# A change to a kernel

A Trainium2 kernel in raw Bass for eight cores. Each change is traced through the code before it is run; then its result is given, and at the end why.

## The inputs

From the reference program:

~~~python
kernel_name = 'mk_vit_tower_d2_tok_img1024_r4_b74220'
~~~

The reference program's inputs, by name, type and shape, before any split over the cores:

~~~text
x: float32 [16, 3, 96, 96]
L0_tok_W1: float32 [768, 256]
L0_tok_b1: float32 [256]
L0_tok_W2: float32 [256, 256]
L0_tok_b2: float32 [256]
L0_attn_qkv_w: float32 [256, 768]
L0_attn_qkv_b: float32 [768]
L0_attn_out_w: float32 [256, 256]
L0_attn_out_b: float32 [256]
L0_attn_w1: float32 [256, 1024]
L0_attn_b1: float32 [1024]
L0_attn_w2: float32 [1024, 256]
L0_attn_b2: float32 [256]
L0_attn_g1: float32 [256]
L0_attn_be1: float32 [256]
L0_attn_g2: float32 [256]
L0_attn_be2: float32 [256]
L0_ffn_shared_up: float32 [2, 128, 256]
L0_ffn_shared_down: float32 [2, 256, 128]
L0_ffn_routed_up: float32 [16, 128, 256]
L0_ffn_routed_down: float32 [16, 256, 128]
L0_ffn_router_w: float32 [16, 256]
L1_attn_Wq: float32 [256, 256]
L1_attn_bq: float32 [256]
L1_attn_Wk: float32 [256, 256]
L1_attn_bk: float32 [256]
L1_attn_Wv: float32 [256, 256]
L1_attn_bv: float32 [256]
L1_attn_Wo: float32 [256, 256]
L1_attn_bo: float32 [256]
L1_ffn_in_proj_w: float32 [4, 768, 256]
L1_ffn_in_proj_b: float32 [4, 768]
L1_ffn_out_proj_w: float32 [4, 256, 256]
L1_ffn_out_proj_b: float32 [4, 256]
L1_ffn_ln1_w: float32 [4, 256]
L1_ffn_ln1_b: float32 [4, 256]
L1_ffn_lin1_w: float32 [4, 1024, 256]
L1_ffn_lin1_b: float32 [4, 1024]
L1_ffn_lin2_w: float32 [4, 256, 1024]
L1_ffn_lin2_b: float32 [4, 256]
L1_ffn_ln2_w: float32 [4, 256]
L1_ffn_ln2_b: float32 [4, 256]
L1_ffn_gate_w: float32 [4, 256]
L1_ffn_gate_b: float32 [4]
~~~

## The kernel

This version passes the check below. Parts that the changes do not touch are left out, as marked.

~~~python
from contextlib import ExitStack
import numpy as np
import concourse.bass as bass
from concourse import mybir
F32 = mybir.dt.float32
ALU = mybir.AluOpType
ACT = mybir.ActivationFunctionType
AX = mybir.AxisListType
P = 128
CORES = 8
IMAGES = 16
IMG = IMAGES // CORES
TOK = 36
T = IMG * TOK
D = 256
C = D // P
HEADS = 16
HD = D // HEADS
PATCH = 768
KP = PATCH // P
# ... lines 21 to 24 left out
BANK = 512
SHARED, ROUTED, TOPK = 2, 16, 4
MOE = SHARED + ROUTED
EXPERTS, TOP2 = 4, 2
LN_EPS = 1e-5
# ... lines 30 to 35 stand in the diff
STACK = max(STACKS)
# ... lines 37 to 43 stand in the diff
def bias_columns():
    names = [("tok_b1", C), ("g1", C), ("be1", C), ("g2", C), ("be2", C), ("l0_b1", FB)]
    for e in range(EXPERTS):
        names += [(f"e{e}_bq", C), (f"e{e}_bk", C), (f"e{e}_bv", C), (f"e{e}_b1", FB),
                  (f"e{e}_g1", C), (f"e{e}_be1", C)]
    at, out = 0, {}
    for name, n in names:
# ... lines 51 to 57 stand in the diff
    for name, n in ROWS.items():
        out[name] = slice(at, at + n)
        at += n
    return out, at
def weight_pieces():
    pieces = [(f"tok_w1{k}", KP // W1_PARTS * D) for k in range(W1_PARTS)]
    pieces += [("tok_w2", C * D), ("l0_qkv", C * 3 * D), ("l0_out", C * D),
# ... lines 65 to 71 stand in the diff
    for name, n in pieces:
        source[name] = slice(at, at + n)
        at += n
    last = f"e{EXPERTS - 1}_qkv"
    held = source[last].start
    for name, n in pieces:
        s = source[name]
# ... lines 79 to 103 stand in the diff
    k[:, K_IDENT:K_IDENT + P] = np.eye(P)
    k[:, K_BLOCK:K_BLOCK + P] = p[:, None] // HD == p[None] // HD
    k[:, K_BLOCK + P:K_HALF] = p[:, None] // HD == np.arange(HC)[None]
    k[:, K_HALF:K_STACK] = p[:, None] // HD % HB == np.arange(HB)[None]
# ... lines 108 to 128 stand in the diff
    source, place, weight_columns, held = weight_pieces()
    with ExitStack() as ctx:
        def sb(name, shape):
            return ctx.enter_context(nc.sbuf_tensor(name, shape, F32))
        def sem(name):
            return ctx.enter_context(nc.semaphore(name))
        a_bank = [ctx.enter_context(nc.psum_tensor(f"a_bank{i}", [P, BANK], F32)) for i in range(3)]
        s_bank = ctx.enter_context(nc.psum_tensor("s_bank", [P, 2, BANK], F32))
        a_bank += [s_bank[:, 0], s_bank[:, 1]]
        f_bank = [ctx.enter_context(nc.psum_tensor(f"f_bank{i}", [P, BANK], F32)) for i in range(3)]
        w = sb("w", [P, held])
        kc = sb("kc", [P, K_SHAPE])
        bias = sb("bias", [P, nbias])
        row = sb("row", [P, nrows])
        first_row = sb("first_row", [P, P])
        zeros = sb("zeros", [P, P])
# ... lines 145 to 156 left out
        xt = sb("xt", [P, C, T])
# ... lines 158 to 162 left out
        def part(partitions, *shape):
            at = taken[0]
            taken[0] = at + int(np.prod(shape))
            assert taken[0] <= HEADS ** 3
            names = "abcd"[:len(shape)]
            return scratch[0:partitions, at:taken[0]].rearrange(
                f"p ({' '.join(names)}) -> p {' '.join(names)}", **dict(zip(names[1:], shape[1:])))
        xp = part(P, KP, T)
        qk_e = part(T, 2 * D)
        qk_pos = part(T, 2 * D)
        vx = part(T, C, IMG, P + HC)
        kv = part(P, C, IMG, P + HC)
        y = part(PADDED, D)
        act_t = scratch[:, 0:MOE * T].rearrange("p (e t) -> p e t", t=T)
        probs = sb("probs", [T, ROUTED])
        gates = sb("gates", [T, ROUTED])
        pick = sb("pick", [T, 4, ROUTED])
# ... lines 180 to 197 stand in the diff
        v_stack = part(STACK * TOK, IMG, D)
        ex = part(PADDED, HEADS, TOK)
        pt = part(STACK * TOK, len(STACKS), PADDED)
# ... lines 201 to 209 left out
        def early_part(*shape):
            nonlocal early
            at, early = early, early + int(np.prod(shape))
# ... lines 213 to 216 left out
        def late_part(*shape, partitions=T):
            nonlocal late
            at, late = late, late + int(np.prod(shape))
            assert late <= late_end
            names = "abc"[:len(shape)]
            return w[0:partitions, at:late].rearrange(
                f"p ({' '.join(names)}) -> p {' '.join(names)}", **dict(zip(names[1:], shape[1:])))
# ... lines 224 to 226 left out
        x1_b = [late_part(D) for _ in range(2)]
        kx.append(late_part(C, HB, T, partitions=P))
        attn_sum = late_part(D)
# ... lines 230 to 237 stand in the diff
        on = sb("on", [PADDED, D])
        ot = sb("ot", [P, C, T])
        x1 = sb("x1", [P, C, T])
        acc = sb("acc", [T, D])
        w_dma = {name: sem(f"{name}_dma") for name in source}
        patch_dma, ident_dma, shape_dma, bias_dma, row_dma, gates_dma = (
            sem(n) for n in ("patch_dma", "ident_dma", "shape_dma", "bias_dma", "row_dma", "gates_dma"))
        zeros_set, row_zero = sem("zeros_set"), sem("row_zero")
        first_row_zero, first_row_set = sem("first_row_zero"), sem("first_row_set")
        norm_centred, norm_ready, norm_ready_act = sem("norm_centred"), sem("norm_ready"), sem("norm_ready_act")
        norm_t_full, norm_t_ready = sem("norm_t_full"), sem("norm_t_ready")
        sum_full = sem("sum_full")
        up_full, hid_ready = sem("up_full"), sem("hid_ready")
        var_ready, rstd_ready = sem("var_ready"), sem("rstd_ready")
        residual_ready = sem("residual_ready")
        half_set, dve_step = sem("half_set"), sem("dve_step")
        tok_full, tok_ready = sem("tok_full"), sem("tok_ready")
        ones_set = sem("ones_set")
        qk_full, v_full = sem("qk_full"), sem("v_full")
        elu_exp, elu_ready = sem("elu_exp"), sem("elu_ready")
        vx_ready, q_t_full, q_t_ready = sem("vx_ready"), sem("q_t_full"), sem("q_t_ready")
        kv_full, kv_ready, y_full, y_ready = sem("kv_full"), sem("kv_ready"), sem("y_full"), sem("y_ready")
        y_t_full, y_t_ready = sem("y_t_full"), sem("y_t_ready")
# ... lines 261 to 272 stand in the diff
        means_ready, logits_full, gate_in, gate_exp, gate_ready = (
            sem(n) for n in ("means_ready", "logits_full", "gate_in", "gate_exp", "gate_ready"))
        gate_t_full, gate_t_ready, base_full, base_ready = (
            sem(n) for n in ("gate_t_full", "gate_t_ready", "base_full", "base_ready"))
        ek_full, eq_full, ev_full, ev_ready = (sem(n) for n in ("ek_full", "eq_full", "ev_full", "ev_ready"))
        ev_copied, ev_dma = sem("ev_copied"), sem("ev_dma")
        q_ready, k_ready = sem("q_ready"), sem("k_ready")
        first_v_full = sem("first_v_full")
        scores_full, scores_in, exp_ready, p_t_full, p_t_ready = (
            sem(n) for n in ("scores_full", "scores_in", "exp_ready", "p_t_full", "p_t_ready"))
        o_full, o_ready, o_t_full, o_t_ready = (sem(n) for n in ("o_full", "o_ready", "o_t_full", "o_t_ready"))
        attn_full, z1_ready, z1_t_full, x1_ready, x1_b_ready = (
            sem(n) for n in ("attn_full", "z1_ready", "z1_t_full", "x1_ready", "x1_b_ready"))
        eup_full, relu_ready = sem("eup_full"), sem("relu_ready")
        gain2_gated, ffn_full, ffn_taken, ffn_centred, acc_ready, out_dma = (
            sem(n) for n in ("gain2_gated", "ffn_full", "ffn_taken", "ffn_centred", "acc_ready", "out_dma"))
        block = ctx.enter_context(nc.Block())
        def weight(name, k, n, cols):
            at = place[name].start + k * n
            return w[:, at + cols.start:at + cols.stop]
        def bc(name, c):
            at = bcol[name][0] + c
            return bias[:, at:at + 1]
        def ident(r, n):
            return kc[r.start:r.stop, K_IDENT + r.start:K_IDENT + r.start + n]
# ... lines 298 to 308 left out
        def routed_place(r):
            if r < ROUTED - 2:
                return [a_bank[0], a_bank[4], a_bank[1], a_bank[3]][r // 2 % 4][0:T, D * (r % 2):D * (r % 2 + 1)]
            return [a_bank[3], f_bank[0]][r - (ROUTED - 2)][0:T, 0:D]
# ... lines 313 to 315 left out
        class Tally:
            def __init__(self, eng):
                self.eng, self.n = eng, {}
# ... lines 319 to 329 stand in the diff
        rstd_of_ffn = [first_root + n for n in (2, 4, 6, 7)]
        @block.sync
        def _(sp):
            def load(name):
# ... lines 334 to 344 left out
            sp.dma_start(kc[:, K_IDENT:K_BLOCK], constants[:, K_IDENT:K_BLOCK]).then_inc(ident_dma, 16)
            for _ in range(2):
                load(next(names))
            sp.dma_start(kc[:, K_BLOCK:], constants[:, K_BLOCK:]).then_inc(shape_dma, 16)
# ... lines 349 to 368 left out
        def _(pool):
            t = Tally(pool)
            def root(n=0):
                t.more(var_ready)
                nc.gpsimd.tensor_tensor(rstd[:, n:n + 1], var_eps[:, n:n + 1], minus_half[:], ALU.pow
                                        ).then_inc(rstd_ready, 1)
            nc.gpsimd.memset(row[:], 0.0).then_inc(row_zero, 1)
            nc.gpsimd.memset(first_row[:], 0.0).then_inc(first_row_zero, 1)
            pool.wait_ge(first_row_zero, 1)
# ... lines 378 to 383 stand in the diff
            root(1)
            pool.wait_ge(shape_dma, 16)
            for i in range(IMG):
                for c in range(C):
                    nc.gpsimd.tensor_copy(vx[:, c, i, P:], kc[tokens, K_IMAGE + i:K_IMAGE + i + 1]
# ... lines 389 to 403 stand in the diff
            pool.wait_ge(norm_ready, 5)
            pool.wait_ge(norm_ready_act, 5)
            for e in range(EXPERTS):
                nc.gpsimd.tensor_tensor(x_ob[:, e], z[:], out_b[:, e], ALU.add).then_inc(x_ob_ready, 1)
            def residual1(e):
                pool.wait_ge(z1_ready, e + 1)
                nc.gpsimd.tensor_tensor(x1_b[e % 2], z[:], gain1[:, e], ALU.mult).then_inc(x1_gained, 1)
                pool.wait_ge(x1_gained, e + 1)
                pool.wait_ge(bias1_ready, 1)
                nc.gpsimd.tensor_tensor(x1_b[e % 2], x1_b[e % 2], bias1[:, e], ALU.add).then_inc(x1_b_ready, 1)
# ... lines 414 to 431 left out
        def _(pe):
            t = Tally(pe)
            def wait_weight(name):
                pe.wait_ge(w_dma[name], 16)
            def project(o, lhs, name, n, cols, kn=C, start=True, stop=True):
                for k in range(kn):
                    last = nc.tensor.matmul(o, lhs[:, k], weight(name, k, n, cols),
                                            start=start and k == 0, stop=stop and k == kn - 1)
                return last
# ... lines 441 to 444 left out
            def stay_warm(o, wait):
                for _ in range(WARM[wait]):
                    nc.tensor.matmul(o[:, 0:P], zeros[:], zeros[:], start=True, stop=True)
            def add_bias(o, name, cols=slice(None)):
                return nc.tensor.matmul(o, first_row[:, 0:o.shape[0]], row[:, rowat[name]][:, cols], start=True, stop=False)
# ... lines 450 to 561 left out
            def moe_up(e, then=None):
                g, j = divmod(e, PER_BANK)
                _, n = UP_GROUPS[g]
# ... lines 565 to 575 left out
            def moe_down(e, c):
# ... lines 577 to 596 left out
                elif r >= 0 and (r % 2 or r == ROUTED - 2):
# ... lines 598 to 601 left out
            for e in range(MOE):
                if e + ahead < MOE:
                    moe_up(e + ahead, e)
                else:
# ... lines 606 to 685 stand in the diff
            t.more(norm_t_ready, C)
            def project_k(e, c):
                wait_weight(f"e{e}_qkv")
# ... lines 689 to 692 left out
                for k in range(C):
                    last = nc.tensor.matmul(k_place(e)[:, T * c:T * (c + 1)],
                                            weight(f"e{e}_qkv", k, 3 * D, slice(D + P * c, D + P * (c + 1))), xt[:, k],
# ... lines 696 to 719 left out
            def project_v(e):
# ... lines 721 to 725 left out
                project(v_place(e), xt, f"e{e}_qkv", 3 * D, slice(2 * D, 3 * D)).then_inc(ev_full, 1)
            def scores(e):
# ... lines 728 to 903 left out
        def _(act_e):
# ... lines 905 to 910 left out
            act_e.dma_start(row[0:1], rows.unsqueeze(0)).then_inc(row_dma, 16)
            def features(o, c):
                return o[:, T * c:T * (c + 1)]
            def scale_chunk():
                t.more(norm_centred)
                act_e.wait_ge(rstd_ready, rstd_of_norm[t.n[norm_centred.name] - 1])
                a.activation(z[:, P:], centred[:, P:], ACT.Identity, scale=rstd[:, 0:1]).then_inc(norm_ready_act, 1)
            def norm_taken(g=None, b=None):
                scale_chunk()
                t.more(norm_t_full)
                if g:
                    a.activation(xt[:, 0], features(a_bank[1], 0), ACT.Identity, scale=bc(g, 0), bias=bc(b, 0)
                                 ).then_inc(norm_t_ready, 1)
                else:
                    a.activation(xt[:, 0], features(a_bank[1], 0), ACT.Copy).then_inc(norm_t_ready, 1)
                t.more(norm_t_full)
            act_e.wait_ge(bias_dma, 16)
            for c in range(C):
                act_e.wait_ge(tok_full, c + 1)
                a.activation(xt[:, c], [a_bank[1], a_bank[0]][c][:, 0:T], ACT.Silu, bias=bc("tok_b1", c)).then_inc(tok_ready, 1)
            norm_taken("g1", "be1")
            nc.scalar.preload_act_table_set("exp_and_others")
            for n, j in enumerate((1, 0)):
                f, bank = slice(D * j, D * (j + 1)), [a_bank[0], f_bank[1]][j][0:T, 0:D]
                act_e.wait_ge(qk_full, n + 1)
                a.activation(qk_e[:, f], bank, ACT.Exp).then_inc(elu_exp, 1)
                a.activation(qk_pos[:, f], bank, ACT.Relu).then_inc(elu_exp, 1)
            act_e.wait_ge(q_t_full, 1)
            a.activation(xt[:].rearrange("p c t -> p (c t)"), a_bank[1][:, 0:C * T], ACT.Copy).then_inc(q_t_ready, 1)
            act_e.wait_ge(y_t_full, 1)
            y_t = a_bank[1][:, 0:C * PADDED].rearrange("p (c r) -> p c r", c=C)
            for i in range(IMG):
                a.activation(xt[:, :, toks_of[i]], y_t[:, :, rows_of[i]], ACT.Copy).then_inc(y_t_ready, 1)
            norm_taken("g2", "be2")
            nc.scalar.preload_act_table_set("gelu_and_others")
            for j in range(FB):
                act_e.wait_ge(up_full, j + 1)
                a.activation(hid[:, j], ffn_bank[j % len(ffn_bank)][:, 0:T], ACT.Gelu, bias=bc("l0_b1", j)).then_inc(hid_ready, 1)
            nc.scalar.preload_act_table_set("exp_and_others")
            norm_taken()
            act_e.wait_ge(router_in, 1)
            a.activation(probs[:], a_bank[3][0:T, 0:ROUTED], ACT.Exp, bias=lim[:, 0:1]).then_inc(router_exp, 1)
            for g in range(MOE // 2):
                act_e.wait_ge(moe_up_full, g + 1)
                a.activation(act_t[:, 2 * g:2 * g + 2].rearrange("p e t -> p (e t)"), f_bank[g % 3][:, 0:2 * T], ACT.Gelu
# ... lines 956 to 979 stand in the diff
                if e == 0:
                    act_e.wait_ge(pads_zero, 2)
                for c in range(C):
                    a.activation(qt[:, e, c, 0:T], features(q_place(e), c), ACT.Identity, bias=bc(f"e{e}_bq", c)
                                 ).then_inc(q_ready, 1)
            def exponentials(e):
                act_e.wait_ge(scores_in, e + 1)
                a.activation(ex[:], ex[:], ACT.Exp, scale=HD ** -0.5).then_inc(exp_ready, 1)
            def probs_t(e):
                act_e.wait_ge(p_t_full, 2 * e + 1)
                a.activation(pt[:, 0:4].rearrange("p g q -> p (g q)"), a_bank[0][0:STACK * TOK, 0:4 * PADDED], ACT.Copy
                             ).then_inc(p_t_ready, 1)
                act_e.wait_ge(p_t_full, 2 * e + 2)
# ... lines 993 to 995 left out
            def outputs_t(e):
                act_e.wait_ge(o_t_full, e + 1)
                for c in range(C):
                    o_t = a_bank[1][:, PADDED * c:PADDED * c + ROW * IMG].rearrange("p (i r) -> p i r", r=ROW)[:, :, 0:TOK]
                    a.activation(ot[:, c].rearrange("p (i t) -> p i t", t=TOK), o_t, ACT.Identity,
                                 bias=bc(f"e{e}_bv", c)).then_inc(o_t_ready, 1)
            def affine1(e):
                act_e.wait_ge(z1_t_full, e + 1)
                for c in range(C):
                    a.activation(x1[:, c], features(a_bank[0], c), ACT.Identity, scale=bc(f"e{e}_g1", c),
                                 bias=bc(f"e{e}_be1", c)).then_inc(x1_ready, 1)
            def copy_v(e):
                act_e.wait_ge(ev_full, e)
                if e > 2:
                    act_e.wait_ge(ev_dma, 16 * IMG * STACK * (e - 2))
                a.activation(v_tok[e % 2], v_place(e), ACT.Copy).then_inc(ev_copied, 1)
            def relu(e, j):
                act_e.wait_ge(eup_full, FB * e + j + 1)
                a.activation(hid[:, j], up_place(j), ACT.Relu, bias=bc(f"e{e}_b1", j)).then_inc(relu_ready, 1)
# ... lines 1015 to 1020 left out
            act_e.wait_ge(gate_in, 1)
            a.activation(gw[:], gw[:], ACT.Exp).then_inc(gate_exp, 1)
# ... lines 1023 to 1053 left out
        def _(dve):
# ... lines 1055 to 1057 left out
            def step(ins):
                done[0] += 1
                ins.then_inc(dve_step, 1)
                dve.wait_ge(dve_step, done[0])
# ... lines 1062 to 1125 left out
            v.tensor_tensor(y.rearrange("p (c s d) -> p c s d", c=C, d=HD),
                            o[:, :, 0:P].rearrange("p c (s d) -> p c s d", d=HD),
                            d2.unsqueeze(3).to_broadcast([PADDED, C, HC, HD]), ALU.mult).then_inc(y_ready, 1)
# ... lines 1129 to 1131 left out
            v.tensor_tensor(h[:], h[:], total, ALU.add).then_inc(residual_ready, 1)
# ... lines 1133 to 1136 left out
            v.tensor_copy(h[:], total).then_inc(residual_ready, 1)
            norm_taken()
            dve.wait_ge(router_full, 1)
            v.tensor_reduce(lim[:], a_bank[3][0:T, 0:ROUTED], AX.X, ALU.max, negate=True).then_inc(router_in, 1)
# ... lines 1141 to 1149 left out
            for r in range(ROUTED):
                if r < ROUTED - 1:
                    dve.wait_ge(routed_full, min(r // 2 + 1, ROUTED // 2 - 1) + (r == ROUTED - 2))
                else:
                    t.more(sum_full)
                if r:
                    dve.wait_ge(routed_summed, r)
                v.scalar_tensor_tensor(h[:], routed_place(r), gates[:, r:r + 1], h[:], ALU.mult, ALU.add
                                       ).then_inc(residual_ready if r == ROUTED - 1 else routed_summed, 1)
            dve.wait_ge(residual_ready, 4)
# ... lines 1160 to 1224 stand in the diff
            v.tensor_copy(h[:], total).then_inc(residual_ready, 1)
            norm_taken()
            dve.wait_ge(norm_t_ready, C * 5)
            tr = xt[:].rearrange("p c (i t) -> p (c i) t", t=TOK)
            v.tensor_copy(xt3[:], tr.unsqueeze(2).to_broadcast([P, C * IMG, STACK, TOK])).then_inc(stacked, 1)
            step(v.tensor_reduce(xm[:].rearrange("p c i -> p (c i)"), tr, AX.X, ALU.add))
            v.tensor_scalar(xm_t[:].rearrange("p c i t -> p (c i) t"),
                            xm[:].rearrange("p c i -> p (c i)").unsqueeze(2).to_broadcast([P, C * IMG, TOK]),
                            1.0 / TOK, None, ALU.mult).then_inc(means_ready, 1)
            def values(e):
# ... lines 1235 to 1245 left out
            def keys(e):
                dve.wait_ge(ek_full, e + 1)
                for c in range(C):
                    v.scalar_tensor_tensor(kx[e][:, c], k_place(e)[:, T * c:T * (c + 1)].unsqueeze(1).to_broadcast([P, HB, T]),
                                           bc(f"e{e}_bk", c), kc[:, K_HALF:K_STACK].unsqueeze(2).to_broadcast([P, HB, T]),
                                           ALU.add, ALU.mult).then_inc(k_ready, 1)
            def shift_scores(e):
                dve.wait_ge(scores_full, 2 * (e + 1))
                s4 = s_bank[0:PADDED, :, 0:C * HB * TOK].rearrange("p b (n k) -> p b n k", k=TOK)
# ... lines 1255 to 1263 left out
            def normalise_out(e):
                dve.wait_ge(o_full, e + 1)
                for r in rows_of:
                    v.tensor_tensor(on[r].rearrange("p (n d) -> p n d", d=HD),
                                    a_bank[2][r, 0:D].rearrange("p (n d) -> p n d", d=HD),
                                    ex_sum[r].unsqueeze(2).to_broadcast([TOK, HEADS, HD]), ALU.mult).then_inc(o_ready, 1)
# ... lines 1270 to 1311 left out
            v.tensor_scalar(gw[:], lg[:, 0:EXPERTS], top[:, 0:1], None, ALU.subtract).then_inc(gate_in, 1)
# ... lines 1313 to 1318 left out
            for e in range(EXPERTS):
# ... lines 1320 to 1324 left out
                else:
# ... lines 1326 to 1330 left out
                    v.scalar_tensor_tensor(gw[:], gw[:], lim[:, 0:1], keep, ALU.mult, ALU.mult).then_inc(gate_ready, 1)
# ... lines 1332 to 1338 left out
                if e == 0:
                    dve.wait_ge(base_full, 1)
                    v.tensor_tensor(acc[:], a_bank[2][0:T, 0:D], h[:], ALU.add).then_inc(base_ready, 1)
                if n + 1 < EXPERTS:
                    values(n + 1)
                    sums(n + 1)
                if e == 0:
                    keys(3)
            ffn_norm(EXPERTS - 1)
            accumulate(EXPERTS - 1)
# ... lines 1349 to 1354 stand in the diff
    import concourse.bacc as bacc
    from concourse.bass_utils import run_bass_kernel_spmd
    a = {k: np.asarray(v) for k, v in inputs.items()}
    patches = a["x"].reshape(CORES, IMG, 3, 6, 16, 6, 16).transpose(0, 2, 4, 6, 1, 3, 5).reshape(CORES, KP, P, T)
    patches = patches.transpose(0, 2, 1, 3)
    order = head_columns(softmax_order())
    ups = np.concatenate([a["L0_ffn_shared_up"], a["L0_ffn_routed_up"]])
    downs = np.concatenate([a["L0_ffn_shared_down"], a["L0_ffn_routed_down"]])
    w = {f"tok_w1{k}": part for k, part in enumerate(np.split(a["L0_tok_W1"], W1_PARTS))}
    w |= {"tok_w2": a["L0_tok_W2"], "l0_qkv": a["L0_attn_qkv_w"], "l0_out": a["L0_attn_out_w"],
          "l0_up": a["L0_attn_w1"], "l0_down": a["L0_attn_w2"]}
    for g, (e, n) in enumerate(UP_GROUPS):
        w[f"moe_up{g}"] = ups[e:e + n].reshape(n * P, D).T
# ... lines 1368 to 1374 stand in the diff
        f = {n: a[f"L1_ffn_{n}"][e] for n in ("in_proj_w", "in_proj_b", "out_proj_w", "out_proj_b", "lin1_w", "lin1_b",
                                              "lin2_w", "lin2_b", "ln1_w", "ln1_b")}
        iw, ib = f["in_proj_w"].T, f["in_proj_b"]
        w[f"e{e}_qkv"] = np.concatenate([iw[:, 0:2 * D], iw[:, 2 * D:][:, order]], axis=1)
        w[f"e{e}_out"] = f["out_proj_w"].T[order]
        w[f"e{e}_up"], w[f"e{e}_down"] = f["lin1_w"].T, f["lin2_w"].T
        vectors |= {f"e{e}_bq": ib[0:D], f"e{e}_bk": ib[D:2 * D], f"e{e}_bv": ib[2 * D:][order],
                    f"e{e}_b1": f["lin1_b"], f"e{e}_g1": f["ln1_w"], f"e{e}_be1": f["ln1_b"]}
    source, _, _, _ = weight_pieces()
# ... lines 1384 to 1390 stand in the diff
        "biases": np.concatenate([vectors[n].reshape(k, P).T for n, (_, k) in bcol.items()], axis=1),
        "rows": np.concatenate([row[n] for n in ROWS]),
        "residuals": np.tile(np.concatenate([a[f"L1_ffn_{n}"].reshape(-1) for n in (
            "out_proj_b", "ln1_w", "ln1_b", "lin2_b", "ln2_w")]), (T, 1)),
        "router": chunks(a["L0_ffn_router_w"].T).reshape(P, C, ROUTED),
        "gate": chunks(a["L1_ffn_gate_w"].T).reshape(P, C, EXPERTS),
# ... lines 1397 to 1408 left out
~~~

## The check

Each version is built for the chip and then run in the instruction-level simulator with its race detector on. The run must end, and the outputs must be finite and agree with the reference within bounds. A version can fail by a data race, a semaphore race, a deadlock, NaN or inf, wrong values, a read of memory that it has not written, or a refusal by the build. The simulator fills memory that was never written with NaN and refuses most reads of bytes that still belong to an earlier tile. The race detector takes semaphore waits and drains, with what follows from them, as order. Queue order serves between TensorE's matmuls and transposes, except in the row-tile case below; on another engine it does not order a compute instruction's write after an earlier compute instruction's read, whatever the distance. It also counts as data races, when nothing orders them, two engines on one PSUM bank and 32-partition quadrant, reads included; two matmuls from different row tiles of one tiling mode into one bank and quadrant; and two Pool instructions in which different Q7 cores both read or both write the same 16 partitions, the cores being counted from each operand's start partition. A wait on an engine's compute instruction covers its earlier compute instructions. Most reads of SBUF or PSUM bytes last written under another tensor's name are refused, padding included.

## Change 1, to the kernel above

~~~diff
--- before.py
+++ after.py
@@ -30,6 +30,7 @@
 ATTN_EPS = 1e-6
 ROW = 64
 PADDED = TOK + ROW
+BLOCK = 32
 HC = P // HD
 HB = HC // 2
 STACKS = [3, 3, 3, 3, 2, 2]
@@ -37,7 +38,7 @@
 STACK_AT = [sum(STACKS[:g]) for g in range(len(STACKS))]
 PER_BANK = BANK // P
 UP_GROUPS = [(e, min(PER_BANK, MOE - e)) for e in range(0, MOE, PER_BANK)]
-WARM = {"load": 11, "part0": 5, "part1": 3, "norm0": 1, "y": 4, "norm1": 9, "norm2": 9, "norm3": 6, "scores": 1, "heads": 5, "rest": 1, "back": 2,
+WARM = {"load": 11, "part0": 5, "part1": 3, "norm0": 1, "y": 4, "norm1": 9, "norm2": 9, "norm3": 4, "probs": 4, "heads": 5, "back": 2,
         "norm4": 8}
 def softmax_order():
     return [c * HC + b * HB + s for b in range(2) for c in range(C) for s in range(HB)]
@@ -51,7 +52,7 @@
         out[name] = (at, n)
         at += n
     return out, at
-ROWS = {"tok_b2": D, "l0_qkv_b": 3 * D, "l0_out_b": D, "l0_b2": D, "l1_qkv_b": 3 * D, "l1_out_b": D,
+ROWS = {"tok_b2": D, "l0_qkv_b": 3 * D, "l0_out_b": D, "l0_b2": D, "l1_qk_b": 2 * D, "l1_v_b": HEADS * BLOCK, "l1_out_b": D,
         "gate_b": EXPERTS}
 def row_places():
     at, out = 0, {}
@@ -65,7 +66,7 @@
                ("l0_up", C * FF), ("l0_down", FB * D)]
     pieces += [(f"moe_up{g}", C * n * P) for g, (_, n) in enumerate(UP_GROUPS)]
     pieces += [(f"moe_down{g}", n * D) for g, (_, n) in enumerate(UP_GROUPS)]
-    pieces += [("l1_qkv", C * 3 * D), ("mix_at", MIX_COLUMNS), ("l1_out", C * D)]
+    pieces += [("l1_qkv", C * 3 * D), ("l1_out", C * D)]
     for e in range(EXPERTS):
         pieces += [(f"e{e}_qkv", C * 3 * D), (f"e{e}_out", C * D), (f"e{e}_up", C * FF), (f"e{e}_down", FB * D)]
     at, source, place = 0, {}, {}
@@ -79,25 +80,19 @@
         place[name] = s if s.start < held else slice(s.start - held + source["l0_down"].start,
                                                      s.stop - held + source["l0_down"].start)
     return source, place, at, held
+GROUPS = P // BLOCK
+SPAN = T // GROUPS
+PAIRS = SPAN // 2
 HALF = HEADS // 2
-FIRST = P // 2
-REST = T - FIRST
-QUERIES = HALF + 1
-SUMMED = 5
-GROUP = 4
-SPAN = 5
-HALVES = 2
-MIX_COLUMNS = 2 * HALVES * 2 * IMG * SPAN + HALVES * IMG * 2 * TOK
-assert REST * HEADS == P
 K_IDENT = 0
 K_BLOCK = K_IDENT + P
 K_HALF = K_BLOCK + P + HC
 K_STACK = K_HALF + HB
 K_IMAGE = K_STACK + D
 K_FIRST = K_IMAGE + IMG
-K_ROLE = K_FIRST + ROUTED
-K_GROUP = K_ROLE + HEADS // 4
-K_SHAPE = K_GROUP + GROUP
+K_OWN = K_FIRST + ROUTED
+K_OTHER = K_OWN + 2
+K_SHAPE = K_OTHER + 2
 def shape_constants():
     k = np.zeros((P, K_SHAPE), np.float32)
     p = np.arange(P)
@@ -108,21 +103,11 @@
     place = np.concatenate([np.arange(n) for n in STACKS])
     k[:, K_STACK:K_IMAGE] = p[:, None] // TOK == np.repeat(place, HD)[None]
     k[:, K_IMAGE:K_FIRST] = p[:, None] // TOK == np.arange(IMG)[None]
-    k[:, K_FIRST:K_ROLE] = np.arange(ROUTED)[None] != 0
-    k[:, K_ROLE:K_GROUP] = p[:, None] // REST % (HEADS // 4) == np.arange(HEADS // 4)[None]
-    k[:, K_GROUP:K_SHAPE] = p[:, None] % GROUP == np.arange(GROUP)[None]
+    k[:, K_FIRST:K_OWN] = np.arange(ROUTED)[None] != 0
+    own = p[:, None] % 2 == np.arange(2)[None]
+    k[:, K_OWN:K_OTHER] = own
+    k[:, K_OTHER:K_SHAPE] = np.where(own, 0, -1000)
     return k
-def mix_places():
-    first = np.zeros((P, 2, HALVES, IMG, 2, SPAN), np.float32)
-    for p in range(P):
-        b, i, s = p // FIRST, p % FIRST // TOK, p % FIRST % TOK
-        for odd in range(2):
-            first[p, odd, (odd + s // GROUP) % HALVES, i, b, (s + GROUP * odd) // (2 * GROUP)] = 1
-    rest = np.zeros((P, HALVES, IMG, 2 * TOK), np.float32)
-    for p in range(P):
-        at = TOK * (p // REST) + FIRST - TOK + p % REST
-        rest[p, at // GROUP % HALVES, IMG - 1, at // (2 * GROUP)] = 1
-    return np.concatenate([first.reshape(P, -1), rest.reshape(P, -1)], axis=1)
 def build_tower(nc, patches, weights, biases, rows, residuals, router, gate, be2, constants, out):
     bcol, nbias = bias_columns()
     rowat, nrows = row_places()
@@ -180,18 +165,15 @@
         top = sb("top", [T, 8])
         lim = sb("lim", [T, 1])
         taken[0] = 0
-        heads_prod = part(P, QUERIES, HEADS, HD)
-        q_sb = part(P, HALF, HD)
-        q_rest = part(P, HD)
-        hs = part(P, QUERIES, HEADS)
-        hlim = part(P, QUERIES)
-        heads_o = part(P, QUERIES, HD)
-        omask = part(P, HALF, GROUP, HD)
-        omask_rest = part(P, GROUP, HD)
-        share = part(P, HALF, GROUP)
-        pe_prod = heads_prod[:, 0:SUMMED].rearrange("p a b d -> p (a b d)").rearrange("p (s a b) -> p s a b", a=SUMMED, b=HEADS)
-        x_first = part(P, C, P)
-        x_rest = part(P, C, P)
+        q_t, k_t, v_t = (part(P, HEADS * BLOCK) for _ in range(3))
+        v_pairs, p_t = (part(P, PAIRS * BLOCK) for _ in range(2))
+        p_exp = part(P, PAIRS, HEADS, 2)
+        even_scores, shifted = (part(P, PAIRS, HEADS) for _ in range(2))
+        row_max = part(P, PAIRS)
+        o_rows = part(P, HEADS, BLOCK)
+        o_sum = part(P, HEADS)
+        o_heads = part(P, D)
+        x_pad = sb("x_pad", [P, C, P])
         taken[0] = 0
         xt3 = part(P, C * IMG, STACK, TOK)
         kx = [part(P, C, HB, T) for _ in range(EXPERTS - 1)]
@@ -230,8 +212,6 @@
         ffn_sum = late_part(D)
         v_tok = [late_part(D) for _ in range(2)]
         v_copies = late_part(IMG, D, partitions=STACK * TOK)
-        k_sb = late_part(HEADS, HD, partitions=P)
-        v_sb = late_part(HD, HEADS, partitions=P)
         qt = sb("qt", [P, EXPERTS, C, PADDED])
         mx = sb("mx", [PADDED, HEADS])
         ex_sum = sb("ex_sum", [PADDED, HEADS])
@@ -261,12 +241,11 @@
         router_full, router_in, router_exp = sem("router_full"), sem("router_in"), sem("router_exp")
         moe_up_full, moe_gelu = sem("moe_up_full"), sem("moe_gelu")
         shared_full, routed_full, routed_summed = sem("shared_full"), sem("routed_full"), sem("routed_summed")
-        rest_step = sem("rest_step")
-        rest_out, dve_products, pe_sums = sem("rest_out"), sem("dve_products"), sem("pe_sums")
-        q_copied, first_copied, pool_products = sem("q_copied"), sem("first_copied"), sem("pool_products")
-        rest_ready, heads_full, heads_in, heads_exp, heads_out = (
-            sem(n) for n in ("rest_ready", "heads_full", "heads_in", "heads_exp", "heads_out"))
-        mix_full, mix_ready = sem("mix_full"), sem("mix_ready")
+        x_pad_zero, heads_full, heads_t, heads_scored = (
+            sem(n) for n in ("x_pad_zero", "heads_full", "heads_t", "heads_scored"))
+        heads_in, heads_exp, heads_summed, heads_out = (
+            sem(n) for n in ("heads_in", "heads_exp", "heads_summed", "heads_out"))
+        out_t_full, out_t_ready = sem("out_t_full"), sem("out_t_ready")
         stacked, pads_zero, x_ob_ready = sem("stacked"), sem("pads_zero"), sem("x_ob_ready")
         attn_taken, residual_dma, bias1_ready, x1_gained = (
             sem(n) for n in ("attn_taken", "residual_dma", "bias1_ready", "x1_gained"))
@@ -319,11 +298,12 @@
             def more(self, s, by=1):
                 self.n[s.name] = self.n.get(s.name, 0) + by
                 self.eng.wait_ge(s, self.n[s.name])
-        score_sums = a_bank[3][:, 0:SUMMED * HEADS].rearrange("p (a h) -> p a h", h=HEADS)
-        value_sums = a_bank[1][:, 0:SUMMED * HD].rearrange("p (a d) -> p a d", d=HD)
-        mixed = a_bank[0][:, 0:IMG * 2 * TOK]
-        on_pe, not_on_pe = slice(0, SUMMED), slice(SUMMED, QUERIES)
-        on_pool = slice(SUMMED, HALF)
+        pair_scores = a_bank[3][:, 0:PAIRS * BLOCK]
+        flat_out = a_bank[4]
+        def spread(o):
+            return o.rearrange("p (b t) -> p b t", t=BLOCK)[:, :, 0:SPAN]
+        def quadrant(n):
+            return slice(BLOCK * n, BLOCK * (n + 1))
         rstd_of_norm = [1, 3, 4, 5, 6]
         first_root = rstd_of_norm[-1] + 1
         rstd_of_attn = [first_root + n for n in (0, 1, 3, 5)]
@@ -378,6 +358,7 @@
             nc.gpsimd.memset(first_row[0:1], 1.0).then_inc(first_row_set, 1)
             nc.gpsimd.memset(minus_half[:], -0.5).then_inc(half_set, 1)
             pool.wait_ge(half_set, 1)
+            nc.gpsimd.memset(x_pad[:], 0.0).then_inc(x_pad_zero, 1)
             for pad in (qt, on):
                 nc.gpsimd.memset(pad[:], 0.0).then_inc(pads_zero, 1)
             root()
@@ -389,15 +370,6 @@
                                           .to_broadcast([T, HC])).then_inc(ones_set, 1)
             for _ in range(3):
                 root()
-            cube = [P, HALF - SUMMED, HEADS, HD]
-            pool.wait_ge(q_copied, 1)
-            pool.wait_ge(first_copied, 1)
-            nc.gpsimd.tensor_tensor(heads_prod[:, on_pool], q_sb[:, on_pool].unsqueeze(2).to_broadcast(cube),
-                                    k_sb.unsqueeze(1).to_broadcast(cube), ALU.mult).then_inc(pool_products, 1)
-            pool.wait_ge(first_copied, 2)
-            pool.wait_ge(heads_exp, 1)
-            nc.gpsimd.tensor_tensor(heads_prod[:, on_pool], hs[:, on_pool].unsqueeze(2).to_broadcast(cube),
-                                    v_sb.unsqueeze(1).to_broadcast(cube), ALU.mult).then_inc(pool_products, 1)
             pool.wait_ge(residual_dma, 16 * 5)
             nc.gpsimd.tensor_tensor(bias1, bias1, bias2, ALU.add).then_inc(bias1_ready, 1)
             root()
@@ -606,80 +578,56 @@
                     for c in range(C):
                         moe_down(e, c)
             pe.wait_ge(routed_summed, ROUTED - 4)
-            q_first, k_first, v_first = a_bank[0][:, 0:P], f_bank[1][:, 0:D], f_bank[2][:, 0:D]
-            halves = [(slice(FIRST * b, FIRST * (b + 1)), slice(P * b, P * (b + 1))) for b in range(2)]
-            for r, f in halves:
-                add_bias(q_first[r], "l1_qkv_b", f)
-            add_bias(k_first, "l1_qkv_b", slice(D, 2 * D))
-            add_bias(v_first, "l1_qkv_b", slice(2 * D, 3 * D))
-            k_rest, q_rest_bank, v_rest = s_bank[:, 1, 0:D], f_bank[0][:, 0:D // 4], f_bank[0][:, 0:D]
-            quarters = [(slice(P // 4 * n, P // 4 * (n + 1)), slice(D // 4 * n, D // 4 * (n + 1))) for n in range(4)]
-            add_bias(k_rest, "l1_qkv_b", slice(D, 2 * D))
+            heads_bank = [a_bank[0][:, 0:D], f_bank[1][:, 0:D]]
+            for j in range(2):
+                add_bias(heads_bank[j], "l1_qk_b", slice(D * j, D * (j + 1)))
+            add_bias(f_bank[2][:], "l1_v_b")
+            for n in range(BANK // P):
+                nc.tensor.matmul(flat_out[:, P * n:P * (n + 1)], first_row[:], first_row[:], start=True, stop=True)
             pe.wait_ge(residual_ready, 4)
             stay_warm(f_bank[0], "norm3")
             norm_transposed()
             wait_weight("l1_qkv")
             t.more(norm_t_ready, C)
-            project(k_first, x_first, "l1_qkv", 3 * D, slice(D, 2 * D), start=False).then_inc(heads_full, 1)
-            for r, f in halves:
-                last = project(q_first[r], x_first[:, :, r], "l1_qkv", 3 * D, f, start=False)
+            for j in range(2):
+                project(heads_bank[j], x_pad, "l1_qkv", 3 * D, slice(D * j, D * (j + 1)), start=False).then_inc(heads_full, 1)
+            v_heads = f_bank[2][:].rearrange("p (g e) -> p g e", e=BLOCK)[:, :, 0:HD]
+            for k in range(C):
+                last = nc.tensor.matmul(v_heads, x_pad[:, k], weight("l1_qkv", k, 3 * D, slice(2 * D, 3 * D)
+                                                                     ).rearrange("p (g d) -> p g d", d=HD),
+                                        start=False, stop=k == C - 1)
             last.then_inc(heads_full, 1)
-            for r, f in quarters:
-                nc.tensor.matmul(q_rest_bank[r], first_row[:, r], row[:, rowat["l1_qkv_b"]][:, f], start=True, stop=False)
-            pe.wait_ge(rest_ready, C)
-            for k in range(C):
-                for r, f in quarters:
-                    nc.tensor.matmul(q_rest_bank[r], x_rest[:, k, r], weight("l1_qkv", k, 3 * D, f),
-                                     start=False, stop=k == C - 1)
-            project(k_rest, x_rest, "l1_qkv", 3 * D, slice(D, 2 * D), start=False).then_inc(heads_full, 1)
-            project(v_first, x_first, "l1_qkv", 3 * D, slice(2 * D, 3 * D), start=False).then_inc(heads_full, 1)
-            stay_warm(a_bank[3], "scores")
-            def sum_products(o):
-                for n in range(HD):
-                    for r in (slice(0, P // 2), slice(P // 2, P)):
-                        last = nc.tensor.matmul(o[r], ident(r, P // 2), pe_prod[r, n].rearrange("p a b -> p (a b)"),
-                                                start=n == 0, stop=n == HD - 1)
-                last.then_inc(pe_sums, 1)
-            pe.wait_ge(dve_products, 1)
-            sum_products(score_sums)
-            pe.wait_ge(rest_step, 1)
-            add_bias(v_rest, "l1_qkv_b", slice(2 * D, 3 * D))
-            project(v_rest, x_rest, "l1_qkv", 3 * D, slice(2 * D, 3 * D), start=False).then_inc(heads_full, 1)
-            pe.wait_ge(residual_ready, 4)
+            pe.wait_ge(heads_t, 2)
+            for n in range(PAIRS):
+                for r in range(GROUPS):
+                    dims = slice(BLOCK * r, BLOCK * r + HD)
+                    last = nc.tensor.matmul(pair_scores[quadrant(r), quadrant(n)], q_t[dims, quadrant(n)],
+                                            k_t[dims, quadrant(n)], start=True, stop=True)
+            last.then_inc(heads_scored, 1)
             add_bias(total, "l1_out_b")
             add_residual(total, h[:])
-            pe.wait_ge(q_copied, 1)
-            stay_warm(a_bank[0], "heads")
-            pe.wait_ge(dve_products, 2)
-            sum_products(value_sums)
-            wait_weight("mix_at")
-            at = weight("mix_at", 0, 0, slice(0, MIX_COLUMNS - HALVES * IMG * 2 * TOK)).rearrange(
-                "p (o f i b m) -> p o f i b m", o=2, f=HALVES, i=IMG, b=2)
-            at_rest = weight("mix_at", 0, 0, slice(MIX_COLUMNS - HALVES * IMG * 2 * TOK, MIX_COLUMNS)).rearrange(
-                "p (f c) -> p f c", f=HALVES)
-            columns = mixed.rearrange("p (i b m) -> p i b m", i=IMG, b=2)
-            def mix(n):
-                first = TOK * n // (2 * GROUP)
-                for f in range(HALVES):
-                    last = nc.tensor.matmul(columns[P // 2 * f:P // 2 * (f + 1), :, :, first:first + SPAN],
-                                            omask[:, n].rearrange("p g d -> p (g d)"), at[:, n % 2, f],
-                                            start=False, stop=n == 0)
-                return last
-            pe.wait_ge(rest_out, 1)
-            for f in range(HALVES):
-                nc.tensor.matmul(mixed[P // 2 * f:P // 2 * (f + 1)], omask_rest.rearrange("p g d -> p (g d)"), at_rest[:, f],
-                                 start=True, stop=False)
-            stay_warm(f_bank[1], "rest")
+            stay_warm(f_bank[0], "probs")
+            pe.wait_ge(heads_t, 4)
+            for turn in range(2):
+                if turn:
+                    pe.wait_ge(heads_summed, 1)
+                for n in range(PAIRS):
+                    for r in range(GROUPS):
+                        half = (r + turn) % 2
+                        places = flat_out[quadrant(2 * (r // 2) + half), 0:HALF * TOK].rearrange("p (h t) -> p h t", t=TOK)
+                        at = SPAN * (r % 2) + 2 * n
+                        probs_t_pair = p_t[quadrant(r), BLOCK * n + HEADS * half:BLOCK * n + HEADS * (half + 1)]
+                        last = nc.tensor.matmul(places[:, :, at:at + 2], v_pairs[quadrant(r), quadrant(n)],
+                                                probs_t_pair.rearrange("p (h t) -> p h t", t=2), start=True, stop=True)
+                last.then_inc(heads_summed, 1)
+            stay_warm(f_bank[0], "heads")
             pe.wait_ge(heads_out, 1)
-            for n in range(HALF - 1, SUMMED - 1, -1):
-                mix(n)
-            pe.wait_ge(heads_out, 2)
-            for n in range(SUMMED - 1, -1, -1):
-                last = mix(n)
-            last.then_inc(mix_full, 1)
-            stay_warm(f_bank[1], "back")
+            for c in range(C):
+                nc.tensor.transpose([a_bank[1], a_bank[0]][c][:, 0:P], o_heads[:, P * c:P * (c + 1)],
+                                    ident(slice(0, P), P)).then_inc(out_t_full, 1)
+            stay_warm(f_bank[0], "back")
             wait_weight("l1_out")
-            pe.wait_ge(mix_ready, 1)
+            pe.wait_ge(out_t_ready, C)
             project(total, xt, "l1_out", D, slice(0, D), start=False).then_inc(sum_full, 1)
             stay_warm(f_bank[0], "norm4")
             norm_transposed()
@@ -956,24 +904,18 @@
                              ).then_inc(moe_gelu, 1)
             nc.scalar.preload_act_table_set("exp_and_others")
             scale_chunk()
-            for c in range(C):
-                t.more(norm_t_full)
-                if c == 0:
-                    a.activation(x_first[:, c].rearrange("p (b t) -> p b t", b=2),
-                                 a_bank[1][:, 0:FIRST].unsqueeze(1).to_broadcast([P, 2, FIRST]), ACT.Copy
-                                 ).then_inc(norm_t_ready, 1)
-                    a.activation(x_rest[:, c].rearrange("p (a t) -> p a t", a=HEADS),
-                                 a_bank[1][:, FIRST:T].unsqueeze(1).to_broadcast([P, HEADS, REST]), ACT.Copy
-                                 ).then_inc(rest_ready, 1)
-            act_e.wait_ge(heads_full, 1)
-            a.activation(k_sb.rearrange("p a d -> p (a d)"), f_bank[1][:, 0:D], ACT.Copy).then_inc(first_copied, 1)
-            act_e.wait_ge(heads_full, 4)
-            a.activation(v_sb, f_bank[2][:, 0:D].rearrange("p (a d) -> p d a", d=HD), ACT.Copy).then_inc(first_copied, 1)
-            for n, own in enumerate((not_on_pe, on_pe)):
-                act_e.wait_ge(heads_in, n + 1)
-                a.activation(hs[:, own], hs[:, own], ACT.Exp, scale=HD ** -0.5).then_inc(heads_exp, 1)
-            act_e.wait_ge(mix_full, 1)
-            a.activation(xt[:], mixed.rearrange("p (m c) -> p c m", c=C), ACT.Copy).then_inc(mix_ready, 1)
+            t.more(norm_t_full)
+            act_e.wait_ge(x_pad_zero, 1)
+            a.activation(spread(x_pad[:, 0]), a_bank[1][:, 0:T].rearrange("p (b t) -> p b t", t=SPAN), ACT.Copy
+                         ).then_inc(norm_t_ready, 1)
+            t.more(norm_t_full)
+            act_e.wait_ge(heads_in, 1)
+            for b in range(2):
+                a.activation(p_exp[:, :, :, b], shifted, ACT.Exp, scale=HD ** -0.5, bias=kc[:, K_OTHER + b:K_OTHER + b + 1]
+                             ).then_inc(heads_exp, 1)
+            act_e.wait_ge(out_t_full, 1)
+            a.activation(xt[:, 0].rearrange("p (b t) -> p b t", t=SPAN), spread(a_bank[1][:, 0:P]), ACT.Copy
+                         ).then_inc(out_t_ready, 1)
             norm_taken()
             def queries(e):
                 act_e.wait_ge(eq_full, e + 1)
@@ -1160,65 +1102,34 @@
             variance(h[:])
             norm(h[:])
             t.more(norm_t_full, C)
-            v.tensor_copy(x_first[:, 1].rearrange("p (b t) -> p b t", b=2),
-                          a_bank[3][:, 0:FIRST].unsqueeze(1).to_broadcast([P, 2, FIRST])).then_inc(norm_t_ready, 1)
-            v.tensor_copy(x_rest[:, 1].rearrange("p (a t) -> p a t", a=HEADS),
-                          a_bank[3][:, FIRST:T].unsqueeze(1).to_broadcast([P, HEADS, REST])).then_inc(rest_ready, 1)
-            def heads_of(o):
-                return o.rearrange("p (a d) -> p a d", d=HD)
-            def shifted(own, scores):
-                n = own.stop - own.start
-                step(v.tensor_reduce(hlim[:, own], scores, AX.X, ALU.max))
-                v.tensor_tensor(hs[:, own], scores, hlim[:, own].unsqueeze(2).to_broadcast([P, n, HEADS]), ALU.subtract
-                                ).then_inc(heads_in, 1)
-            def masked(own, values):
-                cube = [P, own.stop - own.start, GROUP, HD]
-                v.tensor_tensor(omask[:, own], values.unsqueeze(2).to_broadcast(cube),
-                                share[:, own].unsqueeze(3).to_broadcast(cube), ALU.mult).then_inc(heads_out, 1)
-            cube, square, quarter = [P, HD, SUMMED, HEADS], [P, HEADS, HD], [P, HEADS // 4, HD]
-            dve.wait_ge(heads_full, 2)
-            v.tensor_copy(q_sb.rearrange("p a d -> p (a d)"), a_bank[0][:, 0:P]).then_inc(q_copied, 1)
-            dve.wait_ge(q_copied, 1)
-            dve.wait_ge(first_copied, 1)
-            v.tensor_tensor(pe_prod, q_sb[:, on_pe].rearrange("p a d -> p d a").unsqueeze(3).to_broadcast(cube),
-                            heads_of(f_bank[1][:, 0:D]).rearrange("p b d -> p d b").unsqueeze(2).to_broadcast(cube),
-                            ALU.mult).then_inc(dve_products, 1)
+            dve.wait_ge(x_pad_zero, 1)
+            v.tensor_copy(spread(x_pad[:, 1]), a_bank[3][:, 0:T].rearrange("p (b t) -> p b t", t=SPAN)).then_inc(norm_t_ready, 1)
+            def by_pairs(o):
+                return o.rearrange("p (n h t) -> p h n t", h=HEADS, t=2)
+            def doubled(o):
+                return o.rearrange("p (h d) -> p h d", d=HD).unsqueeze(2).to_broadcast([P, HEADS, 2, HD])
+            for n, (bank, t_heads) in enumerate(((a_bank[0], q_t), (f_bank[1], k_t))):
+                dve.wait_ge(heads_full, n + 1)
+                v.transpose(by_pairs(t_heads), doubled(bank[:, 0:D])).then_inc(heads_t, 1)
             dve.wait_ge(heads_full, 3)
-            rest_q = heads_prod[:, HALF, 0:HEADS // 4]
-            v.tensor_tensor(rest_q, heads_of(f_bank[0][:, 0:D // 4]),
-                            kc[:, K_ROLE:K_GROUP].unsqueeze(2).to_broadcast(quarter), ALU.mult).then_inc(rest_step, 1)
-            dve.wait_ge(rest_step, 1)
-            step(v.tensor_reduce(q_rest, rest_q.rearrange("p a d -> p d a"), AX.X, ALU.add))
-            step(v.tensor_tensor(heads_prod[:, HALF], q_rest.unsqueeze(1).to_broadcast(square),
-                                 heads_of(s_bank[:, 1, 0:D]), ALU.mult))
-            v.tensor_reduce(hs[:, HALF], heads_prod[:, HALF], AX.X, ALU.add)
-            dve.wait_ge(pool_products, 1)
-            step(v.tensor_reduce(hs[:, on_pool], heads_prod[:, on_pool], AX.X, ALU.add))
-            shifted(not_on_pe, hs[:, not_on_pe])
-            dve.wait_ge(pe_sums, 1)
-            shifted(on_pe, score_sums)
-            dve.wait_ge(heads_exp, 1)
-            dve.wait_ge(heads_full, 5)
-            v.tensor_tensor(heads_prod[:, HALF], hs[:, HALF].unsqueeze(1).to_broadcast(square),
-                            heads_of(f_bank[0][:, 0:D]).rearrange("p b d -> p d b"), ALU.mult)
-            dve.wait_ge(first_copied, 2)
+            step(v.transpose(by_pairs(v_t), f_bank[2][:].rearrange("p (h n t) -> p h n t", h=HEADS, t=2)))
+            dve.wait_ge(heads_scored, 1)
+            s4 = pair_scores.rearrange("p (n h t) -> p n h t", h=HEADS, t=2)
+            step(v.tensor_scalar(even_scores, s4[:, :, :, 0], kc[:, K_OWN:K_OWN + 1], None, ALU.mult))
+            step(v.scalar_tensor_tensor(shifted, s4[:, :, :, 1], kc[:, K_OWN + 1:K_OWN + 2], even_scores, ALU.mult, ALU.add))
+            step(v.tensor_reduce(row_max, shifted, AX.X, ALU.max))
+            v.tensor_tensor(shifted, shifted, row_max.unsqueeze(2).to_broadcast([P, PAIRS, HEADS]), ALU.subtract
+                            ).then_inc(heads_in, 1)
+            v.transpose(v_pairs, v_t[:, 0:PAIRS * BLOCK]).then_inc(heads_t, 1)
             dve.wait_ge(heads_exp, 2)
-            cube = [P, HEADS, SUMMED, HD]
-            v.tensor_tensor(pe_prod, hs[:, on_pe].rearrange("p a b -> p b a").unsqueeze(3).to_broadcast(cube),
-                            heads_of(f_bank[2][:, 0:D]).unsqueeze(2).to_broadcast(cube), ALU.mult).then_inc(dve_products, 1)
-            step(v.tensor_reduce(hlim, hs, AX.X, ALU.add))
-            step(v.reciprocal(hlim, hlim))
-            group = kc[:, K_GROUP:K_SHAPE]
-            v.tensor_tensor(share, hlim[:, 0:HALF].unsqueeze(2).to_broadcast([P, HALF, GROUP]),
-                            group.unsqueeze(1).to_broadcast([P, HALF, GROUP]), ALU.mult)
-            step(v.tensor_reduce(heads_o[:, HALF], heads_prod[:, HALF], AX.X, ALU.add))
-            v.scalar_tensor_tensor(omask_rest, heads_o[:, HALF].unsqueeze(1).to_broadcast([P, GROUP, HD]), hlim[:, HALF:],
-                                   group.unsqueeze(2).to_broadcast([P, GROUP, HD]), ALU.mult, ALU.mult).then_inc(rest_out, 1)
-            dve.wait_ge(pool_products, 2)
-            step(v.tensor_reduce(heads_o[:, on_pool], heads_prod[:, on_pool], AX.X, ALU.add))
-            masked(on_pool, heads_o[:, on_pool])
-            dve.wait_ge(pe_sums, 2)
-            masked(on_pe, value_sums)
+            v.transpose(p_t, p_exp.rearrange("p n h t -> p (n h t)")).then_inc(heads_t, 1)
+            dve.wait_ge(heads_summed, 2)
+            step(v.transpose(o_rows, flat_out.rearrange("p (s j) -> p j s", j=HEADS)))
+            step(v.reciprocal(o_sum, o_rows[:, :, HD]))
+            v.tensor_tensor(o_heads.rearrange("p (j d) -> p j d", d=HD), o_rows[:, :, 0:HD],
+                            o_sum.unsqueeze(2).to_broadcast([P, HEADS, HD]), ALU.mult).then_inc(heads_out, 1)
+            dve.wait_ge(out_t_full, 2)
+            v.tensor_copy(xt[:, 1].rearrange("p (b t) -> p b t", t=SPAN), spread(a_bank[0][:, 0:P])).then_inc(out_t_ready, 1)
             t.more(sum_full)
             variance(total)
             norm(total)
@@ -1349,6 +1260,9 @@
 def chunks(w):
     k = w.shape[0] // P
     return w.reshape(k, P, -1).transpose(1, 0, 2).reshape(P, -1)
+def padded_heads(b):
+    ones = np.ones((HEADS, 1), np.float32)
+    return np.concatenate([b.reshape(HEADS, HD), ones, 0 * ones.repeat(BLOCK - HD - 1, 1)], axis=1).reshape(-1)
 def head_columns(order):
     return np.concatenate([np.arange(HD * n, HD * (n + 1)) for n in order])
 def kernel(**inputs):
@@ -1368,7 +1282,6 @@
         w[f"moe_down{g}"] = downs[e:e + n].transpose(0, 2, 1).reshape(n * P, D)
     w["l1_qkv"] = np.concatenate([a[f"L1_attn_W{n}"].T for n in "qkv"], axis=1)
     w["l1_out"] = a["L1_attn_Wo"].T
-    w["mix_at"] = mix_places()
     vectors = {"tok_b1": a["L0_tok_b1"], "g1": a["L0_attn_g1"], "be1": a["L0_attn_be1"],
                "g2": a["L0_attn_g2"], "be2": a["L0_attn_be2"], "l0_b1": a["L0_attn_b1"]}
     for e in range(EXPERTS):
@@ -1384,7 +1297,7 @@
     bcol, _ = bias_columns()
     row = {"tok_b2": a["L0_tok_b2"], "l0_qkv_b": a["L0_attn_qkv_b"], "l0_out_b": a["L0_attn_out_b"],
            "l0_b2": a["L0_attn_b2"],
-           "l1_qkv_b": np.concatenate([a["L1_attn_bq"], a["L1_attn_bk"], a["L1_attn_bv"]]),
+           "l1_qk_b": np.concatenate([a["L1_attn_bq"], a["L1_attn_bk"]]), "l1_v_b": padded_heads(a["L1_attn_bv"]),
            "l1_out_b": a["L1_attn_bo"], "gate_b": a["L1_ffn_gate_b"]}
     shared = {
         "weights": np.concatenate([chunks(w[n]) for n in source], axis=1),
~~~

### Trace

1. The hunks in order.
 - `BLOCK = 32` is added; `WARM` drops "scores" and "rest" and gains "probs".
 - `ROWS` splits `l1_qkv_b` (768) into `l1_qk_b` (512) and `l1_v_b` (16*32 = 512).
 - The weight piece `mix_at` goes. `GROUPS = 4`, `SPAN = 72//4 = 18`, `PAIRS = 9` arrive, and `K_OWN`, `K_OTHER` replace role and group columns.
 - Scratch gets `q_t`, `k_t`, `v_t`, `v_pairs`, `p_t`, `p_exp` and others; `x_pad` is its own tensor. `k_sb` and `v_sb` go.
 - Semaphores are replaced; `pair_scores` is a_bank[3] columns 0:288, `flat_out` is a_bank[4] (s_bank half 1).
 - Pool gains `memset(x_pad)` and loses the products.
 - PE: projections, 32-row-tile score matmuls, two-turn output matmuls, transposes.
 - ACT and DVE: matching new consumers. Host: padded bias.

2. Space. `part` asserts `taken[0] <= HEADS ** 3` = 4096 columns. The three head tensors take 3*512 = 1536; `v_pairs` and `p_t` take 2*288, giving 2112; `p_exp` 9*16*2 = 288, giving 2400; two of 144, giving 2688; `row_max` 9, giving 2697; `o_rows` 512, giving 3209; `o_sum` 16, giving 3225; `o_heads` 256, giving 3481. This fits. New SBUF is `x_pad` 256 columns and `row` grows by 256 columns, 2 KiB in all. `kc` loses 4 columns (20+... : old 4+4 after K_ROLE, new 2+2). `mix_at` leaves the weights. The total cannot be formed from the printed lines.

3. `x_pad`. Pool writes zeros, `.then_inc(x_pad_zero, 1)`; ACT waits `x_pad_zero` 1 before writing chunk 0, DVE before chunk 1. `spread` takes [P,128] as [P,4,32] and keeps 18: 72 written columns. PE reads all 128 after `t.more(norm_t_ready, C)`, covering both writers, which themselves waited on the memset. Ordered and fully written. Position 32r+t carries token 18r+t; both sides use `t=SPAN` with 4*18 = 72.

4. Projections. `add_bias` for j=0,1 uses first_row[:,0:128] and row slices of 256 into a_bank[0] and f_bank[1]; `add_bias(f_bank[2][:], "l1_v_b")` covers 512 columns. Is each bank free? `routed_place(14)` is a_bank[3] and 15 is f_bank[0]; r = 0..13 lie in a_bank 0, 4, 1, 3. `pe.wait_ge(routed_summed, ROUTED - 4)` is 12, meaning r = 0..11 were consumed. r = 12: 12//2%4 = 2, a_bank[1]; r = 13 the same. So a_bank[0] (r 0,1,8,9) and a_bank[4] (r 2,3,10,11) are read already. f_bank[1] and f_bank[2] hold gelu inputs, whose readers preceded the last routed matmuls. The flat_out initialiser is four 128-column matmuls of first_row outer first_row: row 0 is ones only in partition 0, so every output is 1.0, finite, in all 128 partitions and 512 columns. That fills the padding later read by the DVE transpose; `first_row` is [1 in partition 0]. No later `start` in that bank damages data, since first_mm clears bits and not data, as the Trainium skill's PSUM page says.

5. V with padding. `v_heads` writes strided columns 32g+d, d<16, `start=False`. Bias set bits on all 512 columns, so these add. Column 16 of each block stays 1.0 from `padded_heads` and 17..31 are 0. Shapes [128,16,16] on both sides. Good: the ones column yields the sum.

6. DVE 32x32 transposes. `v.transpose(by_pairs(q_t), doubled(bank))`: the input stream per partition is h, repeat 2, d: 16*2*16 = 512 elements, blocks of 32 = one head doubled (d, d). After transposition of block h, output partition 32r+j (j = dup*16+d), index t in 0..31 holds token t of quadrant r. The output stream is h, n, t with pattern `p h n t`: per head, block's 32 tokens spread as n in 16 pairs, t in 2: address n*32+h*2+t. So quadrant n of q_t holds, for partitions 32r+d, columns h*2+t: 16 heads by 2 tokens. Is a 4-D operand legal? Partition plus three dims both sides; `doubled` is (16, 2 with step 0, 16), also three. Both fp32, PSUM source, one input. Is dtype a concern? The Trainium skill gives DVE transpose as 32×32 blocks and states no dtype limit. Whether it works with a block split over a strided output rests on a stream-order reading.

7. Scores. For n in 9 pairs and r in 4: output quadrant r of partitions, columns 32n..32n+31; lhsT q_t[32r:32r+16, 32 cols], rhs the same from k_t. K=16, M=32, N=32. Output partition h*2+t (query), column h'*2+t'. Row tile r, column tile r. Do different row tiles meet one bank and quadrant? Row tile r writes only quadrant r, so no clash. Bank a_bank[3]: its last earlier readers are DVE's copy of norm chunk 1 (before norm_t_ready) and r = 14, both before. `wait heads_t, 2` covers q_t, k_t.

8. Own-token selection. Partition parity is t; the constants select even columns where p is even, odd columns where odd: `shifted` = s_even*own0 + s_odd*own1. [P,9,16]. s_bank padding: queries of pad tokens are bias rows only for n<=8 (18 tokens), so n = 9..15 are never read. `row_max` then subtract, in place, after `step`. ACT: p_exp[..., b] = exp(scale*shifted + kOTHER_b), bias 0 or -1000: own token keeps, other underflows to 0. `kc` shape columns were loaded long before by shape_dma; ACT itself has no printed wait on it, but `heads_in` comes from DVE, which used kc after... DVE's own wait on shape_dma is among the left-out lines; Pool's wait on it precedes `ones_set`, and the earlier attention consumed vx, so an order flows through PE to both.

9. `p_t`: transposes p_exp blocks n of 32 columns (h', t'): output partition 32r + h'*2+t', column 32n + (query h*2+t). `v_pairs` transposes v_t[:, 0:288]. v_t: input f_bank[2] as h, 32 elements per head; `by_pairs` places partition 32r+e, column n*32+h*2+t. Transposing block n gives partition 32r+h*2+t, column 32n+e. So contraction over (h', t') of v_pairs[.., e] with p_t gives output e by query, 32 by 16 heads-half. Masked other-token entries are zero. Correct.

10. Semaphore `heads_t`: 2 from q and k, then v_pairs 3 and p_t 4, DVE in order. `heads_exp` 2 before p_t. PE waits 4. Does v_pairs read v_t after `step`? Yes. `shifted` is read by ACT only after `heads_in`.

11. Output tiles. half=(r+turn)%2; output quadrant 2*(r//2)+half. Turn 0: r=0→0, r=1→2*0+1 = 1, r=2→2, r=3→3. Turn 1: r=0→1, r=1→0, r=2→3, r=3→2. Within a turn, row tile r meets its own quadrant alone; between turns PE waits `heads_summed, 1`, which covers row-tile conflicts. Columns: h*36 + at, at = 18*(r%2)+2n, up to 34+1; 8*36 = 288. p_t columns 32n+16half..+16, as (h,2): half the heads. Quadrant 2*img+half holds heads 8half..+7. Disjoint columns by r%2. `start=True` clears bits only.

12. o_rows. `flat_out.rearrange("p (s j) -> p j s", j=HEADS)`: 512 = s 32 by j 16. Block j is columns {16s+j}; transposed, partition 32q+s, row block j, element e. Flat column 16s+j, for <288, s<18: f = h*36+t. So o_heads[32q+s, 16j+d] is flat index 16s+j of quadrant q. The original reshapes heads output [heads, tok, d] flat into rows of 256: flat row = (head*36+t)//16; image 2 per quadrant pair, half offset 288/16 = 18 rows. So token 18(2img+half)+s. It matches `spread` with SPAN=18, and the earlier mix used the same (s+..)/8 with C chunks scramble, m = TOK*n//8.

13. Rows s>=18 come from the ones fill: sum element is 1, reciprocal finite. DVE waits `heads_summed, 2`. The transposes read all o_heads into a_bank[1], a_bank[0]; a_bank[0] earlier read by DVE (heads_t 1) and a_bank[1] by ACT before norm_t_ready. But `total`: which bank? Its definition is left out. The old code used `total` beside a_bank 0, 1, 3, f_bank 1, 2, 0 and s_bank[1], while open, so it lies in a_bank[2] or s_bank half 0, neither touched here. Warm matmuls go to f_bank[0]; r=15 read by residual_ready 4.

14. Tallies. ACT's `norm_t_ready` count: old C from ACT chunk 0 and DVE chunk 1, still 2. ACT's second `t.more(norm_t_full)` kept. `rstd` roots: unchanged. `xt` writes: ACT chunk 0 on out_t_full 1, DVE chunk 1 on 2; old xt readers were the MoE matmuls, finished. PE waits `out_t_ready, C`. scratch aliasing with act_t: DVE's q_t write at columns 0.. (act_t 18*72 = 1296) follows heads_full, after PE's moe reads. Later xt3, kx, alias: xt3 written by DVE after norm 5; k x_part reads by PE completed before sum_full. ACT's p_exp at 2112 precedes. Late regions of `w`, `late` start: removing k_sb and v_sb only shrinks. Removed Pool waits ordered `bias1` by residual_dma still present; what issues that DMA waits is left out and could name a removed semaphore, but none of its lines change in the diff.

15. Forecast: the shapes, counts and bank orders close. The riskiest access is turn 1 writing quadrants of other row tiles, closed by `pe.wait_ge(heads_summed, 1)`; next is the DVE transpose with split patterns, whose builder treatment stays unproven. A pass is expected.

Verdict before the run: it passes the check (chance of passing: 66 in 100).

### Result

The version passed the check. It also gave the right result on a Trainium2 chip.

## Why change 1 passed

A near version failed with a data race:

~~~text
PsumBankConflict: PSUM bank conflict (core 0): PE WRITE(s_bank) and the earlier PE WRITE(s_bank) both use PSUM bank 4, partitions 32-63, and nothing orders them: the earlier instruction is PE instruction #258 and engine PE is only synchronized with PE instructions through #250. PSUM collision: two Tensor Engine matmuls from different row tiles (stationary operands at SBUF partitions 32 and 0, tiling mode 32x32) write the same PSUM bank quadrant (partitions 32-63 and 32-63) without ordering. The PE array runs different row tiles of one tiling mode concurrently; on trn2 this is NRT error 1004 (PSUM_COLLISION) at 4 or more fp32 columns per matmul and silently wrong sums at 1-2 columns.
[cut]
~~~

From that version to this one (the hunks that bear on the fault; 2 others are left out):

~~~diff
--- before.py
+++ after.py
@@ -609,6 +609,8 @@
             stay_warm(f_bank[0], "probs")
             pe.wait_ge(heads_t, 4)
-            for n in range(PAIRS):
-                for turn in range(2):
+            for turn in range(2):
+                if turn:
+                    pe.wait_ge(heads_summed, 1)
+                for n in range(PAIRS):
                     for r in range(GROUPS):
                         half = (r + turn) % 2
@@ -618,10 +620,10 @@
                         last = nc.tensor.matmul(places[:, :, at:at + 2], v_pairs[quadrant(r), quadrant(n)],
                                                 probs_t_pair.rearrange("p (h t) -> p h t", t=2), start=True, stop=True)
-            last.then_inc(heads_summed, 1)
+                last.then_inc(heads_summed, 1)
             stay_warm(f_bank[0], "heads")
             pe.wait_ge(heads_out, 1)
             for c in range(C):
-                nc.tensor.transpose([a_bank[1], a_bank[0]][c][:, 0:T].rearrange("p (b t) -> p b t", t=SPAN),
-                                    o_heads[:, P * c:P * (c + 1)], spread(kc[:, K_IDENT:K_IDENT + P])).then_inc(out_t_full, 1)
+                nc.tensor.transpose([a_bank[1], a_bank[0]][c][:, 0:P], o_heads[:, P * c:P * (c + 1)],
+                                    ident(slice(0, P), P)).then_inc(out_t_full, 1)
             stay_warm(f_bank[0], "back")
             wait_weight("l1_out")
@@ -1121,5 +1124,5 @@
             dve.wait_ge(heads_exp, 2)
             v.transpose(p_t, p_exp.rearrange("p n h t -> p (n h t)")).then_inc(heads_t, 1)
-            dve.wait_ge(heads_summed, 1)
+            dve.wait_ge(heads_summed, 2)
             step(v.transpose(o_rows, flat_out.rearrange("p (s j) -> p j s", j=HEADS)))
             step(v.reciprocal(o_sum, o_rows[:, :, HD]))
~~~

The easiest break is in the matmuls that fill `flat_out`. Each contracts one quadrant `r` (stationary `v_pairs[quadrant(r), quadrant(n)]`) and writes output quadrant `2 * (r // 2) + half`, with `half = (r + turn) % 2`. In turn 0 row tile r writes quadrant r; in turn 1 row tiles 0 and 1 swap quadrants, and so do 2 and 3. Quadrant 1 is therefore written by row tile 1, then by row tile 0, in one bank. The skill's PSUM page says software must order different row tiles there; queue order does not serve.

This version runs all pairs of turn 0 first, increments `heads_summed`, and opens turn 1 with `pe.wait_ge(heads_summed, 1)`. One wait covers the 36 earlier matmuls.

The near version had `for turn in range(2):` inside `for n in range(PAIRS):` with no wait. Its message names PE writes to s_bank bank 4, partitions 32-63, from stationary partitions 32 and 0: likely row tile 1 of turn 0 against row tile 0 of turn 1. DVE's wait rises to 2 to match. The same diff also changes the transposes' output layout; the message says nothing of that.

The trace in hindsight. The forecast was right. Step 11 decided it: distinct quadrants within a turn, and a PE wait on `heads_summed` between turns.

Step 13 is false in one clause: it places `total` in "a_bank[2] or s_bank half 0, neither touched here". The line `a_bank += [s_bank[:, 0], s_bank[:, 1]]` makes s_bank half 0 the same bank as a_bank[3], and `pair_scores` is written there, so that half was no safe place for `total`. Step 8 has its padding aside the wrong way round: pairs 0..8 hold the 18 real tokens of a quadrant, and the bias-only pad tokens are pairs 9..15, which the score matmuls never read. Neither slip changes the forecast.

Steps 8, 13 and 14 rest on left-out lines (DVE's `shape_dma` wait, `total`, the residual loads), and step 12 partly on a guess about the old mix. The run settles the doubt in steps 6 and 15: the split transpose patterns build and give right values, on the chip too.

To carry over. When small matmuls from different row tiles of one tiling mode share a PSUM bank, list row tile against output quadrant for each pass, and look for a semaphore wait or an explicit drain wherever a quadrant passes from one row tile to another.
